# A change to a kernel

A Trainium2 kernel in Tile for eight cores. Each change is traced through the code before it is run; then its result is given, and at the end why.

## The inputs

From the reference program:

~~~python
kernel_name = 'mk_adj_resnorm_d2_adj_256_227f5c'
def setup_float32(seed: int = 0):
    np.random.seed(seed)
    _w = jnp.asarray
    def _rec_inputs():
        import jax
        import jax.numpy as jnp
        _gk = jax.random.key(0)
        x = -0.0003929 + 0.9999 * jax.random.normal(jax.random.fold_in(_gk, 1), (8, 2048, 256), jnp.float32)
        _w = (1.0 + jnp.arange(2048, dtype=jnp.float32)) ** -0.5
        _w = _w / _w.mean()
        _pij = jnp.clip(0.00195312 * _w[:, None] * _w[None, :], 0.0, 1.0)
        _a = jax.random.uniform(jax.random.fold_in(_gk, 2), (2048, 2048)) < _pij
        _a = jnp.logical_or(_a, jnp.swapaxes(_a, -1, -2))
        _a = jnp.logical_or(_a, jnp.eye(2048, dtype=bool))
        _af = _a.astype(jnp.float32)
        _af = _af * jax.random.uniform(jax.random.fold_in(_gk, 3), (2048, 2048), jnp.float32, 0.05, 1)
        adj = _af
        return x, adj
    x, adj = _rec_inputs()
    def _L0_gnn_setup():
        import jax, jax.numpy as jnp
        import numpy as np
        EPS = 1e-05
        def _batchnorm(x, gamma, beta):
            mu = jnp.mean(x, axis=0)
            var = jnp.var(x, axis=0)
            return (x - mu) * jax.lax.rsqrt(var + EPS) * gamma + beta
        key = jax.random.key(0)
        ks = jax.random.split(key, 4)
        b, n, d, h, o = (32, 2048, 256, 512, 256)
        features = jax.random.normal(ks[0], (b, n, d), dtype=jnp.float32)
        A = jax.random.uniform(ks[1], (n, n), dtype=jnp.float32)
        lim1 = float(np.sqrt(6.0 / (d + h)))
        W1 = jax.random.uniform(ks[2], (h, d), minval=-lim1, maxval=lim1, dtype=jnp.float32)
        b1 = jnp.zeros((h,), jnp.float32)
        lim2 = float(np.sqrt(6.0 / (h + o)))
        W2 = jax.random.uniform(ks[3], (o, h), minval=-lim2, maxval=lim2, dtype=jnp.float32)
        b2 = jnp.zeros((o,), jnp.float32)
        g1 = jnp.ones((h,), jnp.float32)
        be1 = jnp.zeros((h,), jnp.float32)
        g2 = jnp.ones((o,), jnp.float32)
        be2 = jnp.zeros((o,), jnp.float32)
        return {'features': features, 'A': A, 'W1': W1, 'b1': b1, 'g1': g1, 'be1': be1, 'W2': W2, 'b2': b2, 'g2': g2, 'be2': be2}
    _L0_gnn_all = _L0_gnn_setup()
    _L0_gnn_in = {k: v for k, v in _L0_gnn_all.items() if k in ('W1', 'b1', 'g1', 'be1', 'W2', 'b2', 'g2', 'be2', )}
    del _L0_gnn_all
    def _L1_gnn_setup():
        import jax, jax.numpy as jnp
        import numpy as np
        B, N, IN_DIM, OUT_DIM, H = (2, 4096, 256, 256, 4)
        HEAD_DIM = OUT_DIM // H
        EDGE_P = 0.01
        key = jax.random.key(0)
        k1, k2, k3 = jax.random.split(key, 3)
        h = jax.random.normal(k1, (B, N, IN_DIM), dtype=jnp.float32)
        W = jax.random.normal(k2, (IN_DIM, 3 * OUT_DIM), dtype=jnp.float32) / np.sqrt(IN_DIM)
        adj = (jax.random.uniform(k3, (N, N)) < EDGE_P).astype(jnp.float32)
        adj = jnp.maximum(adj, jnp.eye(N, dtype=jnp.float32))
        return {'h': h, 'W': W, 'adj': adj}
    _L1_gnn_all = _L1_gnn_setup()
    _L1_gnn_in = {k: v for k, v in _L1_gnn_all.items() if k in ('W', )}
    del _L1_gnn_all
    return {
        "x": x,
        "adj": adj,
        "L0_gnn_W1": _L0_gnn_in["W1"],
        "L0_gnn_b1": _L0_gnn_in["b1"],
        "L0_gnn_g1": _L0_gnn_in["g1"],
        "L0_gnn_be1": _L0_gnn_in["be1"],
        "L0_gnn_W2": _L0_gnn_in["W2"],
        "L0_gnn_b2": _L0_gnn_in["b2"],
        "L0_gnn_g2": _L0_gnn_in["g2"],
        "L0_gnn_be2": _L0_gnn_in["be2"],
        "L1_gnn_W": _L1_gnn_in["W"],
    }
def setup_inputs():
    return {k: jnp.asarray(v).astype(jnp.bfloat16) for k, v in setup_float32(0).items()}
~~~

## The kernel

This version passes the check below.

~~~python
import concourse.bass as bass
from concourse import mybir
FP = mybir.dt.float32
BF = mybir.dt.bfloat16
AF = mybir.ActivationFunctionType
ALU = mybir.AluOpType
AX = mybir.AxisListType
GROUPS = [list(range(8))]
EPS = 1e-5
N = 2048
D = 256
NT = 16
def input_shard_spec():
    return {}
def bc(ap, axis, shape):
    return ap.unsqueeze(axis).to_broadcast(shape)
def after(tc, inst, other, why):
    tc.add_manual_dep(inst.ins, other.ins.name,
                      mybir.DependencyInfo(mybir.DependencyClass.Sync, mybir.DependencyReason.DATA), reason=why)
def kernel(tc, ins, outs):
    nc = tc.nc
    V, S, G, T, SY = nc.vector, nc.scalar, nc.gpsimd, nc.tensor, nc.sync
    x, adj, out = ins["x"], ins["adj"], outs[0]
    W1, W2, W = ins["L0_gnn_W1"], ins["L0_gnn_W2"], ins["L1_gnn_W"]
    cpool = tc.alloc_tile_pool(name="const", bufs=1)
    early = tc.alloc_tile_pool(name="early", bufs=1)
    S.preload_act_table_set("natural_log_exp_and_others")
    pid = SY.partition_id()
    vpid = V.partition_id()
    sh = [early.tile([128, N], BF, name=f"sh{s}") for s in range(2)]
    adjv = adj.rearrange("(p r s) m -> p r s m", r=8, s=2)
    for s in range(2):
        SY.dma_start(out=sh[s][:], in_=adjv[:, bass.ds(pid, 1), s, :].rearrange("p r m -> p (r m)"))
    xb, xlds = [], []
    for b in range(8):
        t = early.tile([128, NT, D], BF, name=f"x{b}")
        xlds.append(SY.dma_start(out=t[:], in_=x[b].rearrange("(p t) d -> p t d", t=NT)))
        xb.append(t)
        if b == 1:
            xown = cpool.tile([128, 8, 2, D], BF, name="xown")
            xv = x.rearrange("b (p r s) d -> p b r (s d)", r=8, s=2)
            lown = SY.dma_start(out=xown[:].rearrange("p b s d -> p b (s d)"),
                                in_=xv[:, :, bass.ds(pid, 1), :].rearrange("p b r f -> p b (r f)"))
            xlds.append(lown)
    for i in range(2, len(xlds)):
        after(tc, xlds[i], xlds[i - 2], "few loads in flight")
    idf = cpool.tile([128, 128], FP, name="idf")
    G.memset(idf[:], 1.0)
    G.affine_select(out=idf[:], in_=idf[:], compare_op=ALU.is_equal, fill=0.0, base=0,
                    pattern=[[-1, 128]], channel_multiplier=1)
    ones = cpool.tile([128, 128], BF, name="ones")
    epsc = cpool.tile([128, 1], FP, name="epsc")
    onec = cpool.tile([128, 1], FP, name="onec")
    idb = cpool.tile([128, 128], BF, name="idb")
    sel = {k: cpool.tile([8 * k, k], FP, name=f"sel{k}") for k in (16, 8, 4)}
    def select(k):
        V.tensor_reduce(out=sel[k][:], in_=idf[0:8 * k, 0:8 * k].rearrange("p (r k) -> p k r", k=k), axis=AX.X, op=ALU.add)
    w1n = early.tile([128, 4, D], BF, name="w1n")
    G.dma_start(out=w1n[:], in_=W1.rearrange("(b p) d -> p b d", p=128))
    w2n = early.tile([128, 2, 512], BF, name="w2n")
    G.dma_start(out=w2n[:], in_=W2.rearrange("(b p) h -> p b h", p=128))
    wq = cpool.tile([128, 2, 768], BF, name="wq")
    G.dma_start(out=wq[:], in_=W.rearrange("(k p) c -> p k c", p=128))
    gb1 = cpool.tile([128, 2, 4], BF, name="gb1")
    G.dma_start(out=gb1[:, 0, :], in_=ins["L0_gnn_g1"].rearrange("(b p) -> p b", p=128))
    G.dma_start(out=gb1[:, 1, :], in_=ins["L0_gnn_be1"].rearrange("(b p) -> p b", p=128))
    gb2 = cpool.tile([128, 2, 2], BF, name="gb2")
    G.dma_start(out=gb2[:, 0, :], in_=ins["L0_gnn_g2"].rearrange("(b p) -> p b", p=128))
    G.dma_start(out=gb2[:, 1, :], in_=ins["L0_gnn_be2"].rearrange("(b p) -> p b", p=128))
    mask = cpool.tile([128, NT, 256], BF, name="mask")
    ATs = early.tile([128, NT, 256], BF, name="ATs")
    w1t = early.tile([128, 2, 512], BF, name="w1t")
    w2t = early.tile([128, 4, D], BF, name="w2t")
    st1 = cpool.tile([128, 4, 4, 6], FP, name="st1")
    st2 = cpool.tile([128, 2, 4, 6], FP, name="st2")
    ps1 = tc.alloc_tile_pool(name="ps1", bufs=1, space=bass.MemoryType.PSUM)
    def gather_sum(pl, k, name):
        pt = ps1.tile([k, 128], FP, name=f"{name}_pt", tag="misc", bufs=2)
        T.transpose(pt[:], pl, idf[:])
        mine = cpool.tile([k, 128], FP, name=f"{name}_mine")
        V.tensor_copy(out=mine[:], in_=pt[:])
        every = cpool.tile([8 * k, 128], FP, name=f"{name}_every")
        with tc.collective(replica_groups=GROUPS, shared_outs=[every[:]], sems=1) as cc:
            (recv,) = cc.sems
            inc = cc.remote_dma_broadcast_einops(every[:], mine[:], remote_sem=recv, repeat="R p f -> S (R p) f")
            trig = cc.last_trigger
            cc.wait_inc(recv, inc, acquire=[every[:]])
        tot = ps1.tile([128, k], FP, name=f"{name}_tot", tag="misc", bufs=2)
        T.matmul(tot[:], lhsT=every[:], rhs=sel[k][:], start=True, stop=True)
        return tot, trig
    shv = [sh[s][:].rearrange("q (p t) -> q t p", t=NT) for s in range(2)]
    rr = cpool.tile([128, 2, 2], FP, name="rr")
    dg = cpool.tile([128, 2, 128], FP, name="dg")
    dsum = cpool.tile([128, 2], FP, name="dsum")
    rs = cpool.tile([128, 2], FP, name="rs")
    pl0 = cpool.tile([128, 16], FP, name="pl0")
    cs = ps1.tile([128, 2, 16], FP, name="cs", tag="misc", bufs=2)
    def diag(s):
        V.tensor_tensor(out=dg[:, s, :],
                        in0=sh[s][:].rearrange("q (p r u) -> q u r p", r=8, u=2)[:, s, bass.ds(vpid, 1), :].rearrange("q r p -> q (r p)"),
                        in1=idf[:], op=ALU.mult)
    with tc.manual_schedule(engines={mybir.EngineType.DVE}):
        V.memset(ones[:], 1.0)
        V.memset(epsc[:], EPS)
        V.memset(onec[:], 1.0)
        V.memset(rr[:], 0.0)
        for s in range(2):
            for t in range(NT):
                T.matmul(cs[:, s, t:t + 1], lhsT=shv[s][:, t, :], rhs=ones[:, 0:1], start=True, stop=True)
        S.activation(ATs[:, 0:8, :].rearrange("p a b -> p (a b)"), sh[0][:], AF.Copy, accum_out=rr[:, 0, 0:1])
        S.activation(ATs[:, 0:4, :].rearrange("p a b -> p (a b)"), sh[1][:, 1024:2048], AF.Copy, accum_out=rr[:, 1, 0:1])
        V.tensor_copy(out=idb[:], in_=idf[:])
        select(16)
        diag(0)
        V.tensor_reduce(out=rr[:, 1, 1:2], in_=sh[1][:, 0:1024], axis=AX.X, op=ALU.add)
        diag(1)
        V.tensor_reduce(out=dsum[:], in_=dg[:], axis=AX.X, op=ALU.add)
        V.tensor_reduce(out=pl0[:], in_=cs[:].rearrange("p s t -> p t s"), axis=AX.X, op=ALU.add)
        V.tensor_reduce(out=rs[:], in_=rr[:], axis=AX.X, op=ALU.add)
        V.tensor_tensor(out=rs[:], in0=rs[:], in1=dsum[:], op=ALU.subtract)
        V.tensor_tensor(out=pl0[:, bass.ds(vpid * 2, 2)], in0=pl0[:, bass.ds(vpid * 2, 2)], in1=rs[:], op=ALU.add)
        deg, trig = gather_sum(pl0[:], 16, "deg")
    select(8)
    select(4)
    for ld in xlds[1:3]:
        after(tc, ld, trig, "the exchange goes ahead of the bulk loads")
    dinv = cpool.tile([128, 16], FP, name="dinv")
    S.activation(dinv[:], deg[:], AF.Ln, bias=onec[:])
    S.activation(dinv[:], dinv[:], AF.Exp, scale=-0.5)
    for q in range(4):
        p = ps1.tile([128, 4, 256], BF, name="trp", tag="w", bufs=3)
        for i in range(4):
            for s in range(2):
                T.transpose(p[:, i, s * 128:(s + 1) * 128], shv[s][:, 4 * q + i, :], idb[:])
        (V.tensor_copy if q % 2 == 0 else S.copy)(out=mask[:, 4 * q:4 * q + 4, :], in_=p[:])
    for b in range(4):
        p = ps1.tile([128, 2, 128], BF, name="wtp", tag="w", bufs=3)
        for k in range(2):
            T.transpose(p[:, k, :], w1n[:, b, k * 128:(k + 1) * 128], idb[:])
        S.copy(out=w1t[:, :, b * 128:(b + 1) * 128], in_=p[:])
    for b in range(2):
        p = ps1.tile([128, 4, 128], BF, name="wtp2", tag="w", bufs=3)
        for k in range(4):
            T.transpose(p[:, k, :], w2n[:, b, k * 128:(k + 1) * 128], idb[:])
        S.copy(out=w2t[:, :, b * 128:(b + 1) * 128], in_=p[:])
    for t in range(NT):
        V.tensor_scalar(out=ATs[:, t, :], in0=mask[:, t, :], scalar1=dinv[:, t:t + 1], scalar2=None, op0=ALU.mult)
    down = cpool.tile([128, 2], FP, name="down")
    V.tensor_copy(out=down[:], in_=dinv[:, bass.ds(vpid * 2, 2)])
    dgi = cpool.tile([128, 2, 128], BF, name="dgi")
    for s in range(2):
        V.tensor_scalar(out=dgi[:, s, :], in0=idb[:], scalar1=down[:, s:s + 1], scalar2=None, op0=ALU.mult)
    dbp = ps1.tile([128, 256], FP, name="dbp", tag="misc", bufs=2)
    T.matmul(dbp[:], lhsT=ones[:], rhs=dgi[:].rearrange("p a b -> p (a b)"), start=True, stop=True)
    dbc = cpool.tile([128, 256], FP, name="dbc")
    V.tensor_copy(out=dbc[:], in_=dbp[:])
    h, oT = [], []
    for c in range(4):
        agg = early.tile([128, 2, 2, 256], BF, name="agg", tag="agg", bufs=2)
        for bb in range(2):
            b = 2 * c + bb
            p = ps1.tile([128, 2, 256], FP, name="aggp", tag="z", bufs=3)
            for d in range(2):
                for t in range(NT):
                    T.matmul(p[:, d, :], lhsT=xb[b][:, t, d * 128:(d + 1) * 128], rhs=ATs[:, t, :], start=(t == 0), stop=False)
                for s in range(2):
                    T.matmul(p[:, d, s * 128:(s + 1) * 128], lhsT=xown[:, b, s, d * 128:(d + 1) * 128], rhs=dgi[:, s, :],
                             start=False, stop=(s == 1))
            V.tensor_tensor(out=agg[:, :, bb, :], in0=p[:], in1=bc(dbc[:], 1, [128, 2, 256]), op=ALU.mult)
        h.append(early.tile([128, 4, 512], BF, name=f"h{c}"))
        for hb in range(4):
            p = ps1.tile([128, 512], FP, name="hp", tag="w", bufs=3)
            for k in range(2):
                T.matmul(p[:], lhsT=w1t[:, k, hb * 128:(hb + 1) * 128], rhs=agg[:, k, :, :].rearrange("p a b -> p (a b)"),
                         start=(k == 0), stop=(k == 1))
            S.copy(out=h[c][:, hb, :], in_=p[:])
            V.bn_stats(out=st1[:, hb, c, :], in_=p[:])
    V.tensor_scalar(out=mask[:], in0=mask[:], scalar1=0.0, scalar2=None, op0=ALU.not_equal)
    def bn_coeffs(st, nb, gb, name):
        mv = cpool.tile([128, nb, 2], FP, name=f"{name}_mv")
        for b in range(nb):
            V.bn_aggr(out=mv[:, b, :], in_=st[:, b, :, :])
        pl = cpool.tile([128, 2, nb], FP, name=f"{name}_pl")
        V.tensor_copy(out=pl[:, 0, :], in_=mv[:, :, 0])
        V.tensor_tensor(out=pl[:, 1, :], in0=mv[:, :, 0], in1=mv[:, :, 0], op=ALU.mult)
        V.tensor_tensor(out=pl[:, 1, :], in0=pl[:, 1, :], in1=mv[:, :, 1], op=ALU.add)
        tot, _ = gather_sum(pl[:].rearrange("p a b -> p (a b)"), 2 * nb, name)
        m = cpool.tile([128, 2, nb], FP, name=f"{name}_m")
        V.tensor_scalar(out=m[:].rearrange("p a b -> p (a b)"), in0=tot[:], scalar1=0.125, scalar2=None, op0=ALU.mult)
        var = cpool.tile([128, nb], FP, name=f"{name}_var")
        V.tensor_tensor(out=var[:], in0=m[:, 0, :], in1=m[:, 0, :], op=ALU.mult)
        V.tensor_tensor(out=var[:], in0=m[:, 1, :], in1=var[:], op=ALU.subtract)
        sc = cpool.tile([128, nb], FP, name=f"{name}_sc")
        S.activation(sc[:], var[:], AF.Ln, bias=epsc[:])
        S.activation(sc[:], sc[:], AF.Exp, scale=-0.5)
        V.tensor_tensor(out=sc[:], in0=sc[:], in1=gb[:, 0, :], op=ALU.mult)
        sf = cpool.tile([128, nb], FP, name=f"{name}_sf")
        V.tensor_tensor(out=sf[:], in0=m[:, 0, :], in1=sc[:], op=ALU.mult)
        V.tensor_tensor(out=sf[:], in0=gb[:, 1, :], in1=sf[:], op=ALU.subtract)
        return sc, sf
    sc1, sf1 = bn_coeffs(st1, 4, gb1, "bn1")
    for c in range(4):
        for b in range(4):
            if b % 2 == 0:
                S.activation(h[c][:, b, :], h[c][:, b, :], AF.Relu, bias=sf1[:, b:b + 1], scale=sc1[:, b:b + 1])
            else:
                V.tensor_scalar(out=h[c][:, b, :], in0=h[c][:, b, :], scalar1=sc1[:, b:b + 1], scalar2=sf1[:, b:b + 1],
                                op0=ALU.mult, op1=ALU.add)
                V.tensor_scalar(out=h[c][:, b, :], in0=h[c][:, b, :], scalar1=0.0, scalar2=None, op0=ALU.max)
        oT.append(cpool.tile([128, 2, 512], BF, name=f"oT{c}"))
        for o in range(2):
            p = ps1.tile([128, 512], FP, name="op", tag="w", bufs=3)
            for k in range(4):
                T.matmul(p[:], lhsT=w2t[:, k, o * 128:(o + 1) * 128], rhs=h[c][:, k, :], start=(k == 0), stop=(k == 3))
            S.copy(out=oT[c][:, o, :], in_=p[:])
            V.bn_stats(out=st2[:, o, c, :], in_=p[:])
    LEAD = 3
    zs = {}
    def skip(g):
        zs[g] = ps1.tile([128, 2, 256], FP, name="z", tag="z", bufs=3)
        T.matmul(zs[g][:], lhsT=idb[:], rhs=xown[:, g, :, :], start=True, stop=False)
    for g in range(LEAD):
        skip(g)
    sc2, sf2 = bn_coeffs(st2, 2, gb2, "bn2")
    ds = cpool.tile([128, 2, 128], BF, name="ds")
    dt_ = cpool.tile([128, 2, 128], BF, name="dt")
    for o in range(2):
        V.tensor_scalar(out=ds[:, o, :], in0=idb[:], scalar1=sc2[:, o:o + 1], scalar2=None, op0=ALU.mult)
        V.tensor_scalar(out=dt_[:, o, :], in0=idb[:], scalar1=sf2[:, o:o + 1], scalar2=None, op0=ALU.mult)
    qt, kvs = [], []
    for g in range(8):
        q = cpool.tile([128, 4, 256], BF, name=f"q{g}")
        G.memset(q[:], 0.0)
        qt.append(q)
        kv = cpool.tile([128, 1032], BF, name=f"kvs{g}")
        G.memset(kv[:, 512:1032], 1.0)
        kvs.append(kv)
    early.release()
    x1 = xown
    late = tc.alloc_tile_pool(name="late", bufs=1, reuse_waits="tile")
    work = tc.alloc_tile_pool(name="work", bufs=2)
    def stats(z, n, nm):
        st = work.tile([128, n, 6], FP, name=f"{nm}st")
        mv = work.tile([128, n, 2], FP, name=f"{nm}mv")
        for i in range(n):
            V.bn_stats(out=st[:, i, :], in_=z[:, i, :])
            V.bn_aggr(out=mv[:, i, :], in_=st[:, i, :])
        return mv
    def rstd(mv, n, nm):
        r = work.tile([128, n], FP, name=f"{nm}r")
        S.activation(r[:], mv[:, :, 1], AF.Ln, bias=epsc[:])
        S.activation(r[:], r[:], AF.Exp, scale=-0.5)
        return r
    def normalise(E, z, mv, r, dst, n):
        for i in range(n):
            E.tensor_scalar(out=dst[:, i, :], in0=z[:, i, :], scalar1=mv[:, i, 0:1], scalar2=r[:, i:i + 1],
                            op0=ALU.subtract, op1=ALU.mult)
    KVR = 5
    def exchange(g, pieces):
        every = late.tile([128, 8, 1032], BF, name="kvr", tag="kvr", bufs=KVR)
        with tc.collective(replica_groups=GROUPS, shared_outs=[every[:]], sems=len(pieces)) as cc:
            incs = [cc.remote_dma_broadcast_einops(every[:, :, a:b], kvs[g][:, a:b], remote_sem=sem, repeat="R p f -> S p R f")
                    for sem, (a, b) in zip(cc.sems, pieces)]
            for sem, inc, (a, b) in zip(cc.sems, incs, pieces):
                cc.wait_inc(sem, inc, acquire=[every[:, :, a:b]])
        return every
    kvr = {}
    half = cpool.tile([128, 2], FP, name="half")
    V.memset(half[:], -0.5)
    def rows(g):
        z = zs[g]
        T.matmul(z[:], lhsT=ones[:], rhs=bc(dt_[:].rearrange("p a b -> p (a b)"), 1, [128, 2, 256]), start=False, stop=False)
        for i in range(2):
            col = (g % 2) * 256 + i * 128
            for o in range(2):
                T.matmul(z[:, i, o * 128:(o + 1) * 128], lhsT=oT[g // 2][:, o, col:col + 128], rhs=ds[:, o, :],
                         start=False, stop=(i == 1 and o == 1))
        mv = stats(z, 2, "ln1")
        normalise(V, z, mv, rstd(mv, 2, "ln1"), x1[:, g, :, :], 2)
    xts = {}
    def turn(g):
        tp = ps1.tile([128, 2, 256], BF, name="tp", tag="w", bufs=3)
        for i in range(2):
            for k in range(2):
                T.transpose(tp[:, k, i * 128:(i + 1) * 128], x1[:, g, i, k * 128:(k + 1) * 128], idb[:])
        xts[g] = work.tile([128, 2, 256], BF, name="xt")
        V.tensor_copy(out=xts[g][:], in_=tp[:])
    def keys(g):
        xt = xts[g]
        kk = ps1.tile([128, 2, 256], FP, name="kk", tag="w", bufs=3)
        for a in range(2):
            for k in range(2):
                T.matmul(kk[:, a, :], lhsT=wq[:, k, 256 + a * 128:256 + (a + 1) * 128], rhs=xt[:, k, :],
                         start=(k == 0), stop=(k == 1))
        S.copy(out=kvs[g][:, 0:512], in_=kk[:].rearrange("p a n -> p (a n)"))
        vp = ps1.tile([128, 2, 256], FP, name="vp", tag="w", bufs=3)
        for i in range(2):
            for k in range(2):
                T.matmul(vp[:, i, :], lhsT=xt[:, k, i * 128:(i + 1) * 128], rhs=wq[:, k, 512:768], start=(k == 0), stop=(k == 1))
        (V.tensor_copy if g % 2 == 0 else S.copy)(
            out=kvs[g][:, 512:1032].rearrange("p (i h d) -> p i h d", i=2, h=4)[:, :, :, 0:64],
            in_=vp[:].rearrange("p i (h d) -> p i h d", h=4))
        if g < KVR:
            kvr[g] = exchange(g, [(0, 512), (512, 1032)] if g == 0 else [(0, 1032)])
    def queries(g):
        xt = xts.pop(g)
        qp = ps1.tile([128, 2, 256], FP, name="qp", tag="w", bufs=3)
        for a in range(2):
            for k in range(2):
                T.matmul(qp[:, a, :], lhsT=wq[:, k, a * 128:(a + 1) * 128], rhs=xt[:, k, :], start=(k == 0), stop=(k == 1))
        qv = qt[g][:].rearrange("p (a b) n -> p a b n", b=2)
        for b in range(2):
            S.copy(out=qv[64 * b:64 * b + 64, :, b, :], in_=qp[64 * b:64 * b + 64, :, :])
    with tc.manual_schedule(engines={mybir.EngineType.PE, mybir.EngineType.Pool}):
        for g in range(LEAD):
            rows(g)
        turn(0)
        for g in range(8):
            if g < 7:
                turn(g + 1)
            keys(g)
            if g + LEAD < 8:
                skip(g + LEAD)
                rows(g + LEAD)
            queries(g)
    ps1.release()
    pss = tc.alloc_tile_pool(name="pss", bufs=3, space=bass.MemoryType.PSUM, reuse_waits="tile")
    psa = tc.alloc_tile_pool(name="psa", bufs=1, space=bass.MemoryType.PSUM, reuse_waits="tile")
    accs, pms = {}, {}
    rc = cpool.tile([128, 8, 2, 4], FP, name="rc")
    WHOLE, HALVES = [0, 1], ([0], [1])
    def scores(g, ii, n, shift=None):
        js, c0, w = ([n], 0, 256) if len(ii) == 2 else ([2 * n, 2 * n + 1], ii[0] * 128, 128)
        s = pss.tile([128, 4, len(js), w], FP, name="s", tag="s")
        for hh in range(4):
            for x_, j in enumerate(js):
                k0 = (hh // 2) * 256 + (j % 2) * 128
                T.matmul(s[:, hh, x_, :], lhsT=kvr[g][:, j // 2, k0:k0 + 128], rhs=qt[g][:, hh, c0:c0 + w], start=True,
                         stop=(shift is None))
                if shift is not None:
                    T.matmul(s[:, hh, x_, :], lhsT=idb[0:4, hh:hh + 1].to_broadcast([4, 128]), rhs=shift[:, c0:c0 + w],
                             start=False, stop=True)
        e = work.tile([128, 4, len(js), w], BF, name="e", tag="e", bufs=3)
        S.activation(e[:], s[:], AF.Exp, scale=0.125)
        pm = work.tile([128, 4, len(js), w], BF, name="pm", tag="pm", bufs=6)
        V.tensor_tensor(out=pm[:], in0=e[:], in1=bc(mask[:, js[0]:js[-1] + 1, c0:c0 + w], 1, [128, 4, len(js), w]), op=ALU.mult)
        pms[g, ii[0], n] = js, pm
    def values(g, ii, n):
        js, pm = pms.pop((g, ii[0], n))
        if n == 0:
            accs[g, ii[0]] = [psa.tile([128, 4, 65], FP, name="acc", tag=f"acc{i}") for i in ii]
        for x_, j in enumerate(js):
            for i in ii:
                c0 = 0 if len(ii) == 1 else i * 128
                for hh in range(4):
                    v0 = 512 + (j % 2) * 260 + hh * 65
                    T.matmul(accs[g, ii[0]][i - ii[0]][:, hh, :], lhsT=pm[:, hh, x_, c0:c0 + 128],
                             rhs=kvr[g][:, j // 2, v0:v0 + 65], start=(j == 0 and hh == 0), stop=(j == NT - 1),
                             skip_group_check=True)
    outv = out.rearrange("b (p r s) d -> b p r (s d)", r=8, s=2)
    def finish(g, ii, quick, flags):
        n, i0 = len(ii), ii[0]
        z = work.tile([128, n, 256], FP, name="z2", tag="z2", bufs=3)
        for i, a in enumerate(accs.pop((g, i0))):
            V.reciprocal(out=rc[:, g, i0 + i, :], in_=a[:, :, 64])
            V.tensor_tensor(out=z[:, i, :].rearrange("p (h d) -> p h d", h=4), in0=a[:, :, 0:64],
                            in1=bc(rc[:, g, i0 + i, :], 2, [128, 4, 64]), op=ALU.mult)
        V.tensor_tensor(out=z[:], in0=z[:], in1=x1[:, g, i0:i0 + n, :], op=ALU.add)
        w = n * 256 + 2 * flags
        y = work.tile([128, w], BF, name="y", tag="y")
        mv = stats(z, n, "ln2")
        yv = y[:, 0:n * 256].rearrange("p (s d) -> p s d", s=n)
        if quick:
            normalise(V, z, mv, rstd(mv, n, "ln2"), yv, n)
        else:
            r = work.tile([128, n], FP, name="ln2p")
            G.tensor_scalar(out=r[:], in0=mv[:, :, 1], scalar1=EPS, scalar2=None, op0=ALU.add)
            G.tensor_tensor(out=r[:], in0=r[:], in1=half[:, 0:n], op=ALU.pow)
            normalise(G, z, mv, r, yv, n)
        if flags:
            safe(y[:, n * 256:w])
        every = late.tile([128, 8, w], BF, name="yr", tag="yr", bufs=2)
        with tc.collective(replica_groups=GROUPS, shared_outs=[every[:]], sems=1) as cc:
            (recv,) = cc.sems
            inc = cc.remote_dma_broadcast_einops(every[:], y[:], remote_sem=recv, repeat="R p f -> S p R f")
            cc.wait_inc(recv, inc, acquire=[every[:]])
        SY.dma_start(out=outv[g][:, :, i0 * 256:(i0 + n) * 256], in_=every[:, :, 0:n * 256])
        return every
    def safe(dst):
        lo = work.tile([128, 64], FP, name="lo")
        flat = rc[:].rearrange("p g i h -> p (g i h)")
        V.tensor_scalar(out=lo[:], in0=flat, scalar1=1e-30, scalar2=None, op0=ALU.is_ge)
        hi = work.tile([128, 64], FP, name="hi")
        V.tensor_scalar(out=hi[:], in0=flat, scalar1=1e20, scalar2=None, op0=ALU.is_le)
        V.tensor_tensor(out=lo[:], in0=lo[:], in1=hi[:], op=ALU.mult)
        V.tensor_reduce(out=dst[:, 0:1], in_=lo[:], axis=AX.X, op=ALU.min)
        V.tensor_copy(out=dst[:, 1:2], in_=dst[:, 0:1])
    steps = [(g, WHOLE, n) for g in range(7) for n in range(NT)] + [(7, ii, n) for ii in HALVES for n in range(8)]
    waiting = []
    def drain(lag):
        last = None
        while len(waiting) > lag:
            g, ii, n = waiting.pop(0)
            values(g, ii, n)
            if n == (15 if len(ii) == 2 else 7):
                last = finish(g, ii, g == 7, g == 7 and ii == [1])
                if g + KVR < 8:
                    kvr[g + KVR] = exchange(g + KVR, [(0, 1032)])
        return last
    def lag(ii, n):
        if len(ii) == 1:
            return (3, 3, 3, 4, 5, 4, 3, 2)[n]
        return 3 if n < 3 or n > 11 else 4 if n == 3 or n > 8 else 5
    with tc.manual_schedule(engines={mybir.EngineType.PE, mybir.EngineType.Pool}):
        for g, ii, n in steps:
            scores(g, ii, n)
            waiting.append((g, ii, n))
            drain(lag(ii, n))
        last = drain(0)
    flag = work.tile([128, 1], BF, name="flag")
    V.tensor_reduce(out=flag[:], in_=last[:, :, 256], axis=AX.X, op=ALU.min)
    cnt = psa.tile([1, 1], FP, name="cnt", tag="acc0")
    T.matmul(cnt[:], lhsT=flag[:], rhs=ones[:, 0:1], start=True, stop=True)
    unsafe = work.tile([1, 1], mybir.dt.int32, name="unsafe")
    V.tensor_scalar(out=unsafe[:], in0=cnt[:], scalar1=127.5, scalar2=None, op0=ALU.is_lt)
    redo = nc.values_load(unsafe[0:1, 0:1], min_val=0, max_val=1)
    with tc.If(redo > 0):
        fb = tc.alloc_tile_pool(name="fb", bufs=1)
        for g in range(8):
            kvr[g] = exchange(g, [(0, 1032)])
            shift = fb.tile([4, 2, 128], BF, name="shift", tag="shift", bufs=1)
            for i in range(2):
                pen = fb.tile([128, 8, 256], BF, name="pen", tag="pen", bufs=1)
                for j in range(NT):
                    p = pss.tile([128, 128], BF, name="pent", tag="s")
                    T.transpose(p[:], mask[:, j, i * 128:(i + 1) * 128], idb[:])
                    V.tensor_scalar(out=pen[:, j // 2, (j % 2) * 128:(j % 2) * 128 + 128], in0=p[:], scalar1=1.0, scalar2=3e38,
                                    op0=ALU.subtract, op1=ALU.mult)
                m = fb.tile([128, 4, 8], FP, name="m", tag="m", bufs=2)
                for r in range(8):
                    s = pss.tile([128, 4, 256], FP, name="sm", tag="s")
                    for hh in range(4):
                        k0 = (hh // 2) * 256
                        T.matmul(s[:, hh, :], lhsT=qt[g][:, hh, i * 128:(i + 1) * 128], rhs=kvr[g][:, r, k0:k0 + 256],
                                 start=True, stop=True)
                    for a in range(2):
                        sm = fb.tile([128, 2, 256], FP, name="smm", tag="smm", bufs=1)
                        V.tensor_tensor(out=sm[:], in0=s[:, 2 * a:2 * a + 2, :], in1=bc(pen[:, r, :], 1, [128, 2, 256]), op=ALU.add)
                        V.tensor_reduce(out=m[:, 2 * a:2 * a + 2, r], in_=sm[:], axis=AX.X, op=ALU.max)
                mx = fb.tile([128, 4], FP, name="mx", tag="mx", bufs=2)
                V.tensor_reduce(out=mx[:], in_=m[:], axis=AX.X, op=ALU.max)
                p = pss.tile([4, 128], FP, name="mt", tag="s")
                T.transpose(p[:], mx[:], idf[:])
                V.tensor_scalar(out=shift[:, i, :], in0=p[:], scalar1=-1.0, scalar2=None, op0=ALU.mult)
            for j in range(NT):
                scores(g, WHOLE, j, shift[:].rearrange("h i n -> h (i n)"))
                values(g, WHOLE, j)
            finish(g, WHOLE, True, False)
        fb.release()
    for p in (psa, pss, work, late, cpool):
        p.release()
~~~

## The check

Each version is built for the chip and then run in the instruction-level simulator with its race detector on. The run must end, and the outputs must be finite and agree with the reference within bounds. A version can fail by a data race, a semaphore race, a deadlock, NaN or inf, wrong values, a read of memory that it has not written, or a refusal by the build. The simulator fills memory that was never written with NaN and refuses most reads of bytes that still belong to an earlier tile. Tile gives a tile its slot at its first write; tiles of one tag take their slots in the order in which the code first writes them, while other ready work may be reordered; a deadlock over slots is found when the kernel is built.

## Change 1, to the kernel above

~~~diff
--- before.py
+++ after.py
@@ -214,13 +214,13 @@
                 T.matmul(p[:], lhsT=w2t[:, k, o * 128:(o + 1) * 128], rhs=h[c][:, k, :], start=(k == 0), stop=(k == 3))
             S.copy(out=oT[c][:, o, :], in_=p[:])
             V.bn_stats(out=st2[:, o, c, :], in_=p[:])
-    LEAD = 3
+    FIRST, LEAD = 4, 3
     zs = {}
-    def skip(g):
-        zs[g] = ps1.tile([128, 2, 256], FP, name="z", tag="z", bufs=3)
+    def skip(g, pool, tag):
+        zs[g] = pool.tile([128, 2, 256], FP, name="z", tag=tag, bufs=2 if tag == "p" else 3)
         T.matmul(zs[g][:], lhsT=idb[:], rhs=xown[:, g, :, :], start=True, stop=False)
     for g in range(LEAD):
-        skip(g)
+        skip(g, ps1, "z")
     sc2, sf2 = bn_coeffs(st2, 2, gb2, "bn2")
     ds = cpool.tile([128, 2, 128], BF, name="ds")
     dt_ = cpool.tile([128, 2, 128], BF, name="dt")
@@ -267,9 +267,13 @@
     kvr = {}
     half = cpool.tile([128, 2], FP, name="half")
     V.memset(half[:], -0.5)
+    def run(pieces):
+        for _ in pieces:
+            pass
     def rows(g):
         z = zs[g]
         T.matmul(z[:], lhsT=ones[:], rhs=bc(dt_[:].rearrange("p a b -> p (a b)"), 1, [128, 2, 256]), start=False, stop=False)
+        yield
         for i in range(2):
             col = (g % 2) * 256 + i * 128
             for o in range(2):
@@ -277,54 +281,59 @@
                          start=False, stop=(i == 1 and o == 1))
         mv = stats(z, 2, "ln1")
         normalise(V, z, mv, rstd(mv, 2, "ln1"), x1[:, g, :, :], 2)
+        yield
     xts = {}
-    def turn(g):
-        tp = ps1.tile([128, 2, 256], BF, name="tp", tag="w", bufs=3)
+    def turn(g, pool, tag):
+        tp = pool.tile([128, 2, 256], BF, name="tp", tag=tag, bufs=2 if tag == "p" else 3)
         for i in range(2):
             for k in range(2):
                 T.transpose(tp[:, k, i * 128:(i + 1) * 128], x1[:, g, i, k * 128:(k + 1) * 128], idb[:])
         xts[g] = work.tile([128, 2, 256], BF, name="xt")
         V.tensor_copy(out=xts[g][:], in_=tp[:])
-    def keys(g):
+        yield
+    def keys(g, pool, tag):
         xt = xts[g]
-        kk = ps1.tile([128, 2, 256], FP, name="kk", tag="w", bufs=3)
+        kk = pool.tile([128, 2, 256], FP, name="kk", tag=tag, bufs=2 if tag == "p" else 3)
         for a in range(2):
             for k in range(2):
                 T.matmul(kk[:, a, :], lhsT=wq[:, k, 256 + a * 128:256 + (a + 1) * 128], rhs=xt[:, k, :],
                          start=(k == 0), stop=(k == 1))
+            yield
         S.copy(out=kvs[g][:, 0:512], in_=kk[:].rearrange("p a n -> p (a n)"))
-        vp = ps1.tile([128, 2, 256], FP, name="vp", tag="w", bufs=3)
+        vp = pool.tile([128, 2, 256], FP, name="vp", tag=tag, bufs=2 if tag == "p" else 3)
         for i in range(2):
             for k in range(2):
                 T.matmul(vp[:, i, :], lhsT=xt[:, k, i * 128:(i + 1) * 128], rhs=wq[:, k, 512:768], start=(k == 0), stop=(k == 1))
-        (V.tensor_copy if g % 2 == 0 else S.copy)(
+            yield
+        (V.tensor_copy if g % 2 == 0 or g >= FIRST else S.copy)(
             out=kvs[g][:, 512:1032].rearrange("p (i h d) -> p i h d", i=2, h=4)[:, :, :, 0:64],
             in_=vp[:].rearrange("p i (h d) -> p i h d", h=4))
-        if g < KVR:
-            kvr[g] = exchange(g, [(0, 512), (512, 1032)] if g == 0 else [(0, 1032)])
-    def queries(g):
+        kvr[g] = exchange(g, [(0, 512), (512, 1032)] if g == 0 else [(0, 1032)])
+    def queries(g, pool, tag):
         xt = xts.pop(g)
-        qp = ps1.tile([128, 2, 256], FP, name="qp", tag="w", bufs=3)
+        qp = pool.tile([128, 2, 256], FP, name="qp", tag=tag, bufs=2 if tag == "p" else 3)
         for a in range(2):
             for k in range(2):
                 T.matmul(qp[:, a, :], lhsT=wq[:, k, a * 128:(a + 1) * 128], rhs=xt[:, k, :], start=(k == 0), stop=(k == 1))
+            yield
         qv = qt[g][:].rearrange("p (a b) n -> p a b n", b=2)
         for b in range(2):
             S.copy(out=qv[64 * b:64 * b + 64, :, b, :], in_=qp[64 * b:64 * b + 64, :, :])
     with tc.manual_schedule(engines={mybir.EngineType.PE, mybir.EngineType.Pool}):
         for g in range(LEAD):
-            rows(g)
-        turn(0)
-        for g in range(8):
-            if g < 7:
-                turn(g + 1)
-            keys(g)
-            if g + LEAD < 8:
-                skip(g + LEAD)
-                rows(g + LEAD)
-            queries(g)
+            run(rows(g))
+        run(turn(0, ps1, "w"))
+        for g in range(FIRST):
+            if g < FIRST - 1:
+                run(turn(g + 1, ps1, "w"))
+            run(keys(g, ps1, "w"))
+            if g + LEAD < FIRST:
+                skip(g + LEAD, ps1, "z")
+                run(rows(g + LEAD))
+            run(queries(g, ps1, "w"))
     ps1.release()
-    pss = tc.alloc_tile_pool(name="pss", bufs=3, space=bass.MemoryType.PSUM, reuse_waits="tile")
+    pss = tc.alloc_tile_pool(name="pss", bufs=2, space=bass.MemoryType.PSUM, reuse_waits="tile")
+    psp = tc.alloc_tile_pool(name="psp", bufs=2, space=bass.MemoryType.PSUM, reuse_waits="tile")
     psa = tc.alloc_tile_pool(name="psa", bufs=1, space=bass.MemoryType.PSUM, reuse_waits="tile")
     accs, pms = {}, {}
     rc = cpool.tile([128, 8, 2, 4], FP, name="rc")
@@ -404,17 +413,28 @@
             values(g, ii, n)
             if n == (15 if len(ii) == 2 else 7):
                 last = finish(g, ii, g == 7, g == 7 and ii == [1])
-                if g + KVR < 8:
-                    kvr[g + KVR] = exchange(g + KVR, [(0, 1032)])
         return last
+    def later(g):
+        skip(g, psp, "p")
+        yield
+        yield from rows(g)
+        for _ in range(3):
+            yield
+        yield from turn(g, psp, "p")
+        yield
+        yield from keys(g, psp, "p")
+        yield from queries(g, psp, "p")
     def lag(ii, n):
         if len(ii) == 1:
             return (3, 3, 3, 4, 5, 4, 3, 2)[n]
         return 3 if n < 3 or n > 11 else 4 if n == 3 or n > 8 else 5
     with tc.manual_schedule(engines={mybir.EngineType.PE, mybir.EngineType.Pool}):
         for g, ii, n in steps:
+            if n == 0 and ii[0] == 0:
+                todo = later(g + FIRST) if g + FIRST < 8 else iter(())
             scores(g, ii, n)
             waiting.append((g, ii, n))
+            next(todo, None)
             drain(lag(ii, n))
         last = drain(0)
     flag = work.tile([128, 1], BF, name="flag")
@@ -457,5 +477,5 @@
                 values(g, WHOLE, j)
             finish(g, WHOLE, True, False)
         fb.release()
-    for p in (psa, pss, work, late, cpool):
+    for p in (psa, psp, pss, work, late, cpool):
         p.release()
~~~

### Trace

1. The hunks in order.
 - `FIRST, LEAD = 4, 3`; `skip` takes a pool and a tag; the tile is 2 KiB, one bank.
 - `run` exhausts a generator; `rows` gets two yields.
 - `turn`, `keys` and `queries` become generators with pool and tag; `bufs=2` for tag "p", 3 otherwise. The copy of `vp` goes to V for g >= 4. `exchange(g)` loses its `if g < KVR`.
 - The prologue runs g = 0..3 only.
 - `pss` goes from 3 to 2 slots; new `psp`, 2 slots.
 - `drain` loses `exchange(g + KVR)`; `later(g)` is new and is stepped once per score step.
 - The release list gains `psp`.

2. PSUM space. A scores tile is [128, 4, 1, 256] FP: 4096 bytes per partition, two banks; a half-group tile [128, 4, 2, 128] is the same. `pss` takes 2 x 2 = 4 banks. `psp` holds z, tp, kk, vp and qp, at most 2048 bytes each: 2 banks. `psa` holds acc0 and acc1, [128, 4, 65] FP = 1040 bytes, one bank each: 2. The sum is 8, the number of banks per partition. Release runs psa, psp, pss, the reverse of allocation. The space fits exactly.

3. Do all generators run to their ends? In the prologue `run` iterates every one. `rows(0..2)` run first, then `turn(0)`. Trip g=0: `turn(1)`, `keys(0)`, `skip(3)`, `rows(3)`, `queries(0)`. Trip g=2: `turn(3)`, whose x1[3] was normalised in trip 0. Trip g=3: `keys(3)` and `queries(3)`, with `turn` skipped. Each `skip` call passes pool and tag; none is left with the old signature.

4. `later(4)` over group 0, one `next` per n. Yields: skip 1; rows 2 and 3; idle 4, 5, 6; turn 7; bare 8; keys 9, 10 (kk) and 11, 12 (vp); the thirteenth call copies vp, runs `exchange` and then the first queries half; the fourteenth does the second half; the fifteenth makes the `qv` copies and ends. Sixteen calls (n = 0..15) are available, and `exchange(4)` falls at n = 12. So `kvr[4]` and `qt[4]` are written in code order well before `scores(4, ..)`. Group 3 produces g = 7 likewise. Groups 4 to 6, and 7 with `ii=[0]`, get `iter(())`; for `ii=[1]` the exhausted iterator remains and `next(todo, None)` returns None.

5. Does an exchange overwrite keys still in use? The tag "kvr" has five slots. Exchanges 0 to 4 take all five. `exchange(5)` comes in group 1 at n = 12 and takes the slot of kvr[0]. The last `values(0, .., 15)` is popped when the queue shrinks to 3 in group 1: before n = 0 three remain, 13, 14, 15; each of n = 0, 1, 2 pops one. So the last reader is written at n = 2, ahead of the exchange. Group 2 and group 3 repeat this for slots 1 and 2. The tile release depends on those readers, and the collective declares `shared_outs=[every[:]]`, so the slot is known to the tracking. The removed `exchange(g + KVR)` had no wait of its own; the reuse wait belongs to the tile in `exchange`.

6. The two psp slots by hand. Group 0: z slot 0, tp slot 1, kk slot 0, vp slot 1, qp slot 0. Group 1: z slot 1, and so on. kk needs z released: `normalise(V, z, ...)` is its last reader, and `turn(4)` transposes x1[4], which that instruction wrote, earlier on the PE queue. vp needs tp released by the copy into xt, which kk also reads. qp waits for S's copy of kk, and the next z for V's copy of vp. No releaser depends on work later in the fixed PE or Pool order, so no cycle forms through these slots.

7. Can two slots of `pss` lock with lag 5? `scores(n)` waits for Exp(n-2). That needs an e slot (3), freed by the mask product n-5, which needs a pm slot (6), freed by values(n-11). At lag 5, after appending n the queue is cut to five, so values(n-5) precede scores(n+1) and six pm tiles suffice. The shorter ring costs overlap, not progress.

8. Pool order. Its manual order becomes exchange 4, finish 0, exchange 5, finish 1, and so on. `exchange(5)` needs kvs[5], made by PE, S and V from work before n = 12 of group 1; none of that work needs a later Pool instruction. Every core runs the same order, so peers meet the same collectives. How `tc.collective` allots its semaphores is not printed; the number of collectives is unchanged.

9. PSUM accumulation. z is opened by `skip` with start=True over its full bank and stays open for two steps while scores run in other banks. The Trainium skill's PSUM page says the clear covers only the bank holding the output, in the quadrants written, so z's partial sum survives. kk's halves share a bank, but each is finished before the next start, and the clear touches bits, not data.

10. Lifetimes after `early.release()`. Late reads include xown, wq, idb, ones, epsc, oT, ds, dt_, mask, qt and kvs: all from `cpool`. `skip(g)` reads xown[:, g] before `normalise` overwrites that g only, and `finish(g)` reads it later. No read lands on released bytes.

11. Operands. V's vp copy has PSUM input and bf16 SBUF output, the form used for even g. G receives nothing in PSUM. The ln1 Ln and Exp now run among the Exps; the preloaded set holds both functions. In the fallback, pent, sm, mt and s each die before the ring comes round twice.

12. Weighing. The riskiest moved access is the remote write into kvr[0]'s slot by `exchange(5)`; it is closed by `every = late.tile(..., tag="kvr", bufs=KVR)` with the last `values(0, ..)` already written at n = 2 of group 1. No fault was found; the remaining doubt is the unseen collective ordering. The forecast is a pass.

Verdict before the run: it passes the check (chance of passing: 87 in 100).

### Result

The version passed the check.

## Why change 1 passed

A near version read memory that it had not written, or went out of bounds:

~~~text
concourse.bass_interp.WorkerFailure: Worker process crashed during simulation: 1 (exit code 1), 2 (exit code 1), 3 (exit code 1), 6 (exit code 1), 7 (exit code 1), 8 (exit code 1)
Worker 1 raised RuntimeError: Attempt to read data for sbuf tensor kvs5_898 (id: 88) accessed memory that's partially uninitialized
(The other workers' errors are in this exception's `raised`, and on stderr.)
~~~

From that version to this one:

~~~diff
--- before.py
+++ after.py
@@ -309,6 +309,5 @@
             out=kvs[g][:, 512:1032].rearrange("p (i h d) -> p i h d", i=2, h=4)[:, :, :, 0:64],
             in_=vp[:].rearrange("p i (h d) -> p i h d", h=4))
-        if g < KVR:
-            kvr[g] = exchange(g, [(0, 512), (512, 1032)] if g == 0 else [(0, 1032)])
+        kvr[g] = exchange(g, [(0, 512), (512, 1032)] if g == 0 else [(0, 1032)])
     def queries(g, pool, tag):
         xt = xts.pop(g)
@@ -415,6 +414,4 @@
             if n == (15 if len(ii) == 2 else 7):
                 last = finish(g, ii, g == 7, g == 7 and ii == [1])
-                if g + KVR < 8:
-                    kvr[g + KVR] = exchange(g + KVR, [(0, 1032)])
         return last
     def later(g):
~~~

The easiest place to break is the read of `kvs[g]` by `exchange(g)`. For g = 4 to 7, `keys(g)` now runs inside `later(g)`, one yield per score step. Its last write, the copy of `vp`, comes on the thirteenth `next`, at n = 12 of the group four earlier. The line that keeps it right is `kvr[g] = exchange(g, ...)`, now unconditional and directly after that copy.

The near version kept `if g < KVR` there and `kvr[g + KVR] = exchange(g + KVR, [(0, 1032)])` in `drain`, after `finish(g)`. `finish(0)` falls at n = 2 of group 1, so `exchange(5)` was written ten steps before `kvs[5]` was complete. Only `G.memset(kv[:, 512:1032], 1.0)` had touched it, and columns 0 to 511 held nothing. The message names `kvs5_898` as "partially uninitialized".

In the kernel before the change, the same `drain` line was safe because `keys(0)` to `keys(7)` all ran before the first score step.

The rule, from the code and the message: a send must stand after the writes of its source. Moving it later is safe for the destination too: `exchange(5)` follows the last `values(0, ...)`, whose slot it reuses.

On a chip. No chip run of this version is shown, and a pass in the simulator leaves that open.

The trace in hindsight. Step 4 decided it: recounted, the thirteenth call copies `vp`, then sends, at n = 12. Step 8 adds that `exchange(5)` needs no later Pool instruction; its "before n = 12" is loose, since the copy of `vp` is itself written at n = 12, directly ahead of the send. Step 5's slot reuse recounts correctly: the last read of `kvr[0]` is written at n = 2 of group 1.

Step 12 ranks the destination slot as the riskiest access, while the near version failed at the source, which steps 4 and 8 close.

The pass settles, for the simulator, the doubts over the eight PSUM banks, the two-slot rings and the collective order. Step 8 rests partly on the unprinted semaphore allotment and says so. The `redo` arm's execution is not shown by this result.

To carry over. When a producer is moved from a prologue into a stepped generator, find the step of its last write and check that every send of that buffer is written after it. A send left at an earlier loop event reads unfilled bytes.
